# A change to a kernel

A Trainium2 kernel in Tile for eight cores. Each change is traced through the code before it is run; then its result is given, and at the end why.

## The inputs

From the reference program:

~~~python
kernel_name = 'mk_seq_preln_d2_jaxref_r8_ad51bc'
~~~

The reference program's inputs, by name, type and shape, before any split over the cores:

~~~text
L0_attn_x: bfloat16 [2, 1024, 128]
L0_attn_ln_gamma: bfloat16 [128]
L0_attn_ln_beta: bfloat16 [128]
L0_attn_w_qkv: bfloat16 [128, 3072]
L0_attn_w_out: bfloat16 [1024, 128]
L0_ffn_switch_w: bfloat16 [128, 8]
L0_ffn_switch_b: bfloat16 [8]
L0_ffn_w1: bfloat16 [8, 128, 512]
L0_ffn_b1: bfloat16 [8, 512]
L0_ffn_w2: bfloat16 [8, 512, 128]
L0_ffn_b2: bfloat16 [8, 128]
L1_attn_Wq: bfloat16 [128, 128]
L1_attn_bq: bfloat16 [128]
L1_attn_Wk: bfloat16 [128, 128]
L1_attn_bk: bfloat16 [128]
L1_attn_Wv: bfloat16 [128, 128]
L1_attn_bv: bfloat16 [128]
L1_attn_Wo: bfloat16 [128, 128]
L1_attn_bo: bfloat16 [128]
L1_ffn_W_r: bfloat16 [128, 128]
L1_ffn_W_k: bfloat16 [128, 128]
L1_ffn_W_v: bfloat16 [128, 128]
L1_ffn_mu_r: bfloat16 [128]
L1_ffn_mu_k: bfloat16 [128]
~~~

## The kernel

This version passes the check below. Parts that the changes do not touch are left out, as marked.

~~~python
import numpy as np
import ml_dtypes
from concourse import mybir, bass
from concourse.libnrt import get_dma_mask_from_physical, logical_to_physical_core_id
ACT = mybir.ActivationFunctionType
ALU = mybir.AluOpType
BF = mybir.dt.bfloat16
F32 = mybir.dt.float32
AX = mybir.AxisListType
POOL = mybir.EngineType.Pool
GROUPS = [list(range(8))]
HALVES = [[0, 1, 2, 3], [4, 5, 6, 7]]
EPS = 1e-5
def input_shard_spec():
    return {"L0_attn_x": ("core_a", None, None)}
def _bf(a):
    return np.ascontiguousarray(a, dtype=np.float32).astype(ml_dtypes.bfloat16)
def _rope_tables():
    inv = 1.0 / 10000.0 ** (np.arange(0, 64, 2, dtype=np.float32) / 64.0)
    pos = np.maximum(np.arange(1024, dtype=np.float32) - 1.0, 0.0)
    ang = inv[:, None] * pos[None, :]
    c, s = np.cos(ang), np.sin(ang)
# ... lines 23 to 56 left out
CHUNKS = [(0, 4), (4, 2), (6, 2)]
def kernel(tc, ins, outs):
    nc = tc.nc
    out = outs[0]
    V, S, G, T = nc.vector, nc.scalar, nc.gpsimd, nc.tensor
    x = ins["L0_attn_x"]
    NCH = len(CHUNKS)
# ... lines 64 to 67 left out
    sb = tc.alloc_tile_pool(name="sb", bufs=1)
    wk = tc.alloc_tile_pool(name="wk", bufs=3)
    psS = tc.alloc_tile_pool(name="psS", bufs=2, space=bass.MemoryType.PSUM)
    psV = tc.alloc_tile_pool(name="psV", bufs=1, space=bass.MemoryType.PSUM)
    psM = tc.alloc_tile_pool(name="psM", bufs=2, space=bass.MemoryType.PSUM)
    def mk(shape, dt, name):
        return sb.tile(shape, dt, name=name)
    def misc(shape, dt=F32):
        return psM.tile(shape, dt, tag="m", name="m")
    sched = tc.manual_schedule(
        engines={mybir.EngineType.PE, mybir.EngineType.Activation, mybir.EngineType.DVE}
# ... lines 79 to 87 left out
    W = mk([128, 3, 256], BF, "W")
# ... lines 89 to 106 left out
    for c, (m0, nm) in enumerate(CHUNKS):
# ... lines 108 to 114 left out
    WO = mk([128, 8, 128], BF, "WO")
# ... lines 116 to 121 left out
    W1 = mk([128, 8, 512], BF, "W1")
    nc.sync.dma_start(out=W1[:], in_=ins["L0_ffn_w1"].rearrange("e c f -> c e f"))
    B1 = mk([8, 512], BF, "B1")
# ... lines 125 to 142 left out
    def heat(n):
        d = psS.tile([128, 2, 512], F32, name="s")
        for _ in range(n):
            T.matmul(d[:, 0, :], warm[:, 0:128], warm[:], start=True, stop=True)
# ... lines 147 to 149 left out
    VT = mk([128, 8, 4, 65], BF, "VT")
    G.memset(VT[:, :, :, 64:65], 1.0)
    VX = mk([128, 8, 4, 128], BF, "VX")
# ... lines 153 to 177 left out
    def ln0_scale(h):
        for m in range(4 * h, 4 * h + 4):
            xz = xzs[m] = mk([128, 128], BF, f"xz{m}")
            V.tensor_scalar(xz[:], xa[:, m, :], mv[:, m, 0:1], rs[:, m:m + 1], ALU.subtract, ALU.mult)
# ... lines 182 to 191 left out
                S.activation(xnT[:, o], pf, ACT.Identity, bias=gbf[:, 1:2], scale=gbf[:, 0:1])
    QT = [mk([128, 1024], BF, f"QT{p}") for p in range(2)]
    KT = [mk([128, 1024], BF, f"KT{p}") for p in range(2)]
    def qk_proj(s, p, h, dst, early=True):
        o = slice(512 * h, 512 * h + 512)
        wa = W[:, s, 128 * p:128 * p + 128]
        wb = Wsw[:, s, 2 * p:2 * p + 2, :, :].rearrange("p h u c -> p (h u c)")
        t1 = wk.tile([128, 2, 512], BF, name="t1")
        a = psS.tile([128, 2, 512], F32, name="s")
        T.matmul(a[:, 0, :], wa, xnT[:, o], start=True, stop=True)
        T.matmul(a[:, 1, :], wb, xnT[:, o], start=True, stop=True)
        t0 = wk.tile([128, 2, 512], BF, name="t0")
        for i in range(2):
            S.copy(t0[:, i, :], a[:, i, :])
            V.tensor_mul(t1[:, i, :], t0[:, i, :], rope[:, i, o])
        V.tensor_add(dst[:, o], t1[:, 0, :], t1[:, 1, :])
    def qk_late(s, p, h, dst):
        o = slice(512 * h, 512 * h + 512)
        wa = W[:, s, 128 * p:128 * p + 128]
        wb = Wsw[:, s, 2 * p:2 * p + 2, :, :].rearrange("p h u c -> p (h u c)")
        t1 = wk.tile([128, 2, 512], BF, name="t1")
        for i, w in enumerate((wa, wb)):
            a = misc([128, 512])
            T.matmul(a[:], w, xnT[:, o], start=True, stop=True)
            V.tensor_mul(t1[:, i, :], a[:], rope[:, i, o])
            if i == 1:
                (V if (s, p, h) == (1, 0, 1) else G).tensor_add(dst[:, o], t1[:, 0, :], t1[:, 1, :])
            yield
    def v_proj(t2_, act=False):
        a = misc([128, 2, 256])
        for i in range(2):
            t = 2 * t2_ + i
            T.matmul(a[:, i, :], xnT[:, 128 * t:128 * t + 128], W[:, 2, :], start=True, stop=True)
        o = VT[:, 2 * t2_:2 * t2_ + 2, :, 0:64]
        i_ = a[:].rearrange("p t (h c) -> p t h c", h=4)
        if act:
            S.copy(o, i_)
        else:
            V.tensor_copy(o, i_)
# ... lines 231 to 233 left out
    ln0_scale(0)
    ln0_out(0)
    ln0_scale(1)
    qk_proj(0, 0, 0, QT[0], early=True)
    qk_proj(1, 0, 0, KT[0], early=True)
    ln0_out(1)
    v_proj(0, act=True)
    def rest_proj():
        yield from qk_late(1, 0, 1, KT[0])
        v_proj(1)
        yield
        v_proj(2)
        yield
        v_proj(3)
        yield
        for args in ((0, 1, 0, QT[1]), (1, 1, 0, KT[1]), (1, 1, 1, KT[1]), (0, 0, 1, QT[0]), (0, 1, 1, QT[1])):
            for _ in qk_late(*args):
                yield
                yield
    WT = mk([128, 7, 128], BF, "WT")
    colf = mk([128, 5], F32, "colf")
    swf = mk([128, 8], F32, "swf")
# ... lines 256 to 260 left out
    def consts():
        V.tensor_copy(ccf[:], ccst[:, 256:259])
        V.tensor_copy(amf[:], amask)
        V.tensor_copy(swf[:], sw[:])
        G.memset(onef[:], 1.0)
        V.tensor_copy(rowf[:], rows[:])
        for e in range(8):
            G.memset(iota[:, e:e + 1], float(e))
        yield
        for g0, g1 in ((0, 4), (4, 7)):
            pw = misc([128, 4, 128], BF)
            for i in range(g0, g1):
                T.transpose(pw[:, i - g0, :], Wraw[:, i, :], ident)
            V.tensor_copy(WT[:, g0:g1, :], pw[:, 0:g1 - g0, :])
            yield
        V.tensor_copy(colf[:], cols[:])
        yield
    def group_send(srcs, dst, dst_of):
        with tc.collective(replica_groups=GROUPS, shared_outs=[dst], sems=1, alternate_barrier_sems=True) as cc:
            (r,) = cc.sems
            for arm in tc.SwitchCoreId([POOL], n=128):
                me = arm.logical % 8
                base = arm.logical - me
                g0 = me - me % 4
                phys = [logical_to_physical_core_id(base + g0 + k, node_id_4=arm.node_id_4) for k in range(4)]
                masks = _masks4(arm.pa.phys, phys)
                cc.remote_dma_fused([
                    bass.RemoteDMATransfer(
                        srcs=[bass.Src(srcs(k))],
                        dsts=[bass.Dst(dst_of(me % 4, k), rid=arm.pa.rid, pnc=phys[k] % 8, write_sem=r.sem)],
                        dma_engine_mask=masks[k],
                    )
                    for k in range(4)
                ])
            cc.wait_inc(r, 16, acquire=[dst])
    def layer_norm(xt, n, o):
        s6 = wk.tile([128, 6], F32, name="s6")
        m2 = wk.tile([128, 2], F32, name="m2")
        r1 = wk.tile([128, 1], F32, name="r1")
        ve = wk.tile([128, 1], F32, name="ve")
        V.bn_stats(s6[0:n, :], xt)
        V.bn_aggr(m2[0:n, :], s6[0:n, :])
        V.tensor_scalar(ve[0:n, :], m2[0:n, 1:2], EPS, None, ALU.add)
        G.tensor_tensor(r1[0:n, :], ve[0:n, :], mhalf[0:n, 0:1], ALU.pow)
        V.tensor_scalar(o, xt, m2[0:n, 0:1], r1[0:n, 0:1], ALU.subtract, ALU.mult)
    def ln_steps(xt, n, o, extra=None):
        s6 = wk.tile([128, 6], F32, name="s6")
        m2 = wk.tile([128, 2], F32, name="m2")
        r1 = wk.tile([128, 1], F32, name="r1")
        ve = wk.tile([128, 1], F32, name="ve")
        V.bn_stats(s6[0:n, :], xt)
        V.bn_aggr(m2[0:n, :], s6[0:n, :])
        V.tensor_scalar(ve[0:n, :], m2[0:n, 1:2], EPS, None, ALU.add)
        G.tensor_tensor(r1[0:n, :], ve[0:n, :], mhalf[0:n, 0:1], ALU.pow)
        if extra:
            extra()
        yield
        V.tensor_scalar(o, xt, m2[0:n, 0:1], r1[0:n, 0:1], ALU.subtract, ALU.mult)
        yield
    RC = [[mk([128, 128 * nm], BF, f"R{c}{p}") for p in range(2)] for c, (m0, nm) in enumerate(CHUNKS)]
    def pipeline(work, scores, values, ready):
        i, q = 0, []
        while i < len(work) or q:
            if i < len(work) and ready(work[i]):
                q.append((work[i], scores(*work[i])))
                i += 1
                yield
                if len(q) < 3 and i < len(work) and ready(work[i]):
                    continue
            if q:
                w, pt = q.pop(0)
                values(*w, pt)
            yield
    def attn_all():
        pvs = {}
        def scores(c, p, u):
            m0, nm = CHUNKS[c]
            nq = 128 * nm
            per = 4 // nm
            s = psS.tile([128, 2, 512], F32, name="s")
            for i in range(per):
                t = per * u + i
                for a in range(2):
                    T.matmul(
                        s[:, a, nq * i:nq * i + nq], KT[p][64 * a:64 * a + 64, 128 * t:128 * t + 128],
                        QT[p][64 * a:64 * a + 64, 128 * m0:128 * m0 + nq],
                        start=True, stop=True, tile_position=(64 * a, 0), skip_group_check=True,
                    )
            pt = wk.tile([128, 2, per, nq], BF, name="pt")
            S.activation(pt[:].rearrange("p a i q -> p a (i q)"), s[:, :, 0:per * nq], ACT.Exp, scale=0.125)
            return pt
        def values(c, p, u, pt):
            m0, nm = CHUNKS[c]
            per = 4 // nm
            if u == 0:
                pvs[c, p] = [psV.tile([128, 4, 65], F32, name=f"pv{a}") for a in range(2)]
# ... lines 357 to 367 left out
            cx = wk.tile([128, 4, 2, 64], BF, name="cx")
            for a in range(2):
                rc = wk.tile([128, 4], F32, name="rc")
# ... lines 371 to 374 left out
            cf = cx[:].rearrange("p m a c -> p (m a c)")
            R = RC[c][p]
            group_send(lambda k: cf[32 * k:32 * k + 32, 0:128 * nm], R[:], lambda me, k: R[32 * me:32 * me + 32, :])
        work = [(c, p, u) for c in range(NCH) for p in range(2) for u in range(2 * CHUNKS[c][1])]
        yield from pipeline(work, scores, values, lambda w: True)
    x2 = [mk([32 * nm, 128], F32, f"x2{c}") for c, (m0, nm) in enumerate(CHUNKS)]
    pay = [mk([128, 34 * nm], BF, f"pay{c}") for c, (m0, nm) in enumerate(CHUNKS)]
    HT = [mk([128, 4, 34 * nm], BF, f"HT{c}") for c, (m0, nm) in enumerate(CHUNKS)]
    halo_src = mk([128, 2, 9], BF, "halo_src")
    G.memset(halo_src[:, :, 0:1], 0.0)
    def tail(c, idle):
        m0, nm = CHUNKS[c]
        n = 32 * nm
        def evac(o, i, alt):
            if idle and alt:
                S.copy(o, i)
            else:
                V.tensor_copy(o, i)
        cts = []
        for p in range(2):
            pt = misc([128, 4, 128], BF)
            for m in range(nm):
                T.transpose(pt[:, m, :], RC[c][p][:, 128 * m:128 * m + 128], ident)
            ct = wk.tile([128, 4, 4, 32], BF, name="ct")
            V.tensor_copy(
                ct[:, :, 0:nm, :].rearrange("p h m r -> p m h r"),
                pt[:, 0:nm, :].rearrange("p m (h r) -> p m h r", h=4),
            )
            cts.append(ct)
            yield
        po = misc([128, 128])
        for p in range(2):
            for hg in range(4):
                T.matmul(
                    po[0:n, :], cts[p][:, hg, 0:nm, :].rearrange("p m r -> p (m r)"), WO[:, 2 * hg + p, :],
                    start=(hg + p == 0), stop=(hg + p == 4), skip_group_check=True,
                )
        x1 = wk.tile([128, 128], F32, name="x1")[0:n, :]
        V.tensor_add(x1, po[0:n, :], xo[c][:])
        yield
        tt = wk.tile([128, 128], F32, name="tt")[0:n, :]
        yield from ln_steps(x1, n, tt)
        tb = wk.tile([128, 128], BF, name="tb")[0:n, :]
        V.tensor_copy(tb, tt)
        ptf = misc([128, 128])
        T.transpose(ptf[:, 0:n], tt, idf[0:n, 0:n])
        tTf = wk.tile([128, 128], F32, name="tTf")
        V.tensor_copy(tTf[:, 0:n], ptf[:, 0:n])
        yield
        pl = misc([128, 8])
        T.matmul(pl[0:n, :], tTf[:, 0:n], swf[:], start=True, stop=False)
        T.matmul(pl[0:n, :], onef[:, 0:n], rowf[:, 0:8], start=False, stop=True)
        lg = wk.tile([128, 8], F32, name="lg")[0:n, :]
        V.tensor_copy(lg, pl[0:n, :])
        mx = wk.tile([128, 8], F32, name="mx")[0:n, :]
        ix = wk.tile([128, 8], mybir.dt.uint32, name="ix")[0:n, :]
        V.max_with_indices(mx, ix, lg)
        ixf = wk.tile([128, 1], F32, name="ixf")[0:n, :]
        V.tensor_copy(ixf, ix[:, 0:1])
        mask = wk.tile([128, 8], BF, name="mask")[0:n, :]
        V.tensor_scalar(mask, iota[0:n, :], ixf, None, ALU.is_equal)
        yield
        dm = wk.tile([128, 8, 128], BF, name="dm")
        te = wk.tile([128, 8, 128], BF, name="te")
        for h in range(2):
            e0 = slice(4 * h, 4 * h + 4)
            V.tensor_mul(
                dm[0:n, e0, 0:n], ident[0:n, 0:n].unsqueeze(1).to_broadcast([n, 4, n]),
                mask[:, e0].unsqueeze(2).to_broadcast([n, 4, n]),
            )
        nm_ = wk.tile([128, 1], F32, name="nm")[0:n, :]
        V.tensor_scalar(nm_, mx[:, 0:1], -1.0, None, ALU.mult)
        yield
        pes = []
        for h in range(2):
            e0 = slice(4 * h, 4 * h + 4)
            pe = misc([128, 4, 128])
            T.matmul(pe[:, :, 0:n], tb, dm[0:n, e0, 0:n], start=True, stop=True)
            evac(te[:, e0, 0:n], pe[:, :, 0:n], h == 0)
            yield
        ex = wk.tile([128, 8], F32, name="ex")[0:n, :]
        den = wk.tile([128, 1], F32, name="den")[0:n, :]
        S.activation(ex, lg, ACT.Exp, bias=nm_, accum_out=den)
        pm = misc([8, 128], BF)
        T.transpose(pm[:, 0:n], mask, ident[0:n, 0:n])
        mT = wk.tile([8, 128], BF, name="mT")[:, 0:n]
        V.tensor_copy(mT, pm[:, 0:n])
        gate = wk.tile([128, 1], F32, name="gate")[0:n, :]
        V.reciprocal(gate, den)
        gm = wk.tile([128, 8], F32, name="gm")[0:n, :]
        V.tensor_scalar(gm, mask, gate, 0.5, ALU.mult, ALU.mult)
        yield
        gl = wk.tile([128, 4, 128], BF, name="gl")
        xhs, ths = [], []
        for h in range(2):
            ph = misc([128, 2, 128])
            for f2 in range(2):
                f = 2 * h + f2
                for e in range(8):
                    T.matmul(
                        ph[:, f2, 0:n], W1[:, e, 128 * f:128 * f + 128], te[:, e, 0:n], start=(e == 0), stop=False
                    )
                T.matmul(ph[:, f2, 0:n], B1[:, 128 * f:128 * f + 128], mT, start=False, stop=True)
                if f2 == 0:
                    yield
            xh = wk.tile([128, 2, 128], BF, name="xh")[:, :, 0:n]
            evac(xh, ph[:, :, 0:n], True)
            sq = wk.tile([128, 2, 128], BF, name="sq")[:, :, 0:n]
            V.tensor_mul(sq, xh, xh)
            V.tensor_scalar(sq, sq, 0.044715, 1.0, ALU.mult, ALU.add)
            V.tensor_mul(sq, sq, xh)
            yield
            th = wk.tile([128, 2, 128], BF, name="th")[:, :, 0:n]
            S.activation(th, sq, ACT.Tanh, scale=0.7978845608028654)
            xhs.append(xh)
            ths.append(th)
        pb = misc([128, 128])
        T.matmul(pb[0:n, :], mT, B2[:], start=True, stop=True)
        xc = x2[c][:]
        V.scalar_tensor_tensor(xc, pb[0:n, :], gate, x1, ALU.mult, ALU.add)
        for h in range(2):
            V.scalar_tensor_tensor(gl[:, 2 * h:2 * h + 2, 0:n], ths[h], 1.0, xhs[h], ALU.add, ALU.mult)
        yield
        for h in range(2):
            py = misc([128, 4, 128])
            for f in range(4):
                T.matmul(
                    py[0:n].rearrange("p e d -> p (e d)"), gl[:, f, 0:n], W2[:, 4 * h:4 * h + 4, f, :],
                    start=(f == 0), stop=(f == 3),
                )
            for e in range(4):
                V.scalar_tensor_tensor(xc, py[0:n, e, :], gm[:, 4 * h + e:4 * h + e + 1], xc, ALU.mult, ALU.add)
            yield
        x2b = wk.tile([128, 128], BF, name="x2b")[0:n, :]
        h2 = wk.tile([128, 128], BF, name="h2")[0:n, :]
        yield from ln_steps(xc, n, h2, lambda: V.tensor_copy(x2b, xc))
        pt = misc([128, 2, 128], BF)
        T.transpose(pt[:, 1, 0:n], x2b, ident[0:n, 0:n])
        T.transpose(pt[:, 0, 0:n], h2, ident[0:n, 0:n])
        pc = pay[c]
        evac(pc[:, 0:n], pt[:, 0, 0:n], True)
        hl = halo_src[:, :, m0 + 1:m0 + nm + 1]
        V.tensor_copy(hl, pt[:, :, 0:n].rearrange("p u (m r) -> p u m r", r=32)[:, :, :, 31])
        hs = wk.tile([128, 2, 4], F32, name="hs")[:, :, 0:nm]
        V.tensor_scalar(hs, halo_src[:, :, m0:m0 + nm], ccf[:, 0:1], None, ALU.mult)
        V.scalar_tensor_tensor(
            pc[:, n:n + 2 * nm].rearrange("p (u m) -> p u m", u=2), hl, ccf[:, 1:2], hs, ALU.mult, ALU.add
        )
        H = HT[c]
        group_send(lambda k: pc[:], H[:], lambda me, k: H[:, (me - k) % 4, :])
        yield
    Q4 = [mk([128, 4, 33 * nm], BF, f"Q4{c}") for c, (m0, nm) in enumerate(CHUNKS)]
    K1 = mk([128, 8, 128], BF, "K1")
    KA = mk([128, 8, 128], BF, "KA")
    KB = mk([128, 8, 128], BF, "KB")
    VM = mk([128, 8, 128], BF, "VM")
    VXv = VX[:].rearrange("p t a (g b d) -> p t a g b d", g=4, b=4)
    done = set()
    def prep(c, idle):
        m0, nm = CHUNKS[c]
        n = 32 * nm
        H = HT[c]
# ... lines 537 to 543 left out
            V.tensor_scalar(ko[:, 2:4], ki[:, 2:4], colf[:, 1:2], None, ALU.add)
        else:
            V.tensor_scalar(ko, ki, colf[:, 1:2], None, ALU.add)
        yield
        pq = misc([128, 4, 33])
        T.matmul(pq[:, 0:nm, 1:33], WT[:, 0, :], H[:, 0, 0:n], start=True, stop=True, skip_group_check=True)
        T.matmul(pq[:, 0:nm, 0], WT[:, 0, :], H[:, 3, n:n + nm], start=True, stop=True, skip_group_check=True)
        for a in range(4):
            V.tensor_scalar(
                Q4[c][:, a, :], pq[:, 0:nm, :].rearrange("p m r -> p (m r)"), colf[:, 0:1], amf[:, a:a + 1],
                ALU.add, ALU.mult,
            )
        yield
        V.tensor_mul(KA[:, ms, :], K1[:, ms, :], ccst[:, 0:128].unsqueeze(1).to_broadcast([128, nm, 128]))
        (V if idle else G).tensor_mul(
            KB[:, ms, :], K1[:, ms, :], ccst[:, 128:256].unsqueeze(1).to_broadcast([128, nm, 128])
        )
        yield
        pvv = misc([128, 4, 128])
        for m in range(nm):
            for s in range(4):
# ... lines 565 to 573 left out
        for a in range(4):
            V.tensor_copy(VXv[:, ms, a, :, a, :], Vv[:, :, :, a, :])
        done.add(c)
        yield
    nd = []
    started = set()
    def pv_mm(o, bank, quads, lhs, rhs, tp):
        st_ = any((bank, q) not in started for q in quads)
        started.update((bank, q) for q in quads)
        T.matmul(o, lhs, rhs, start=st_, stop=False, tile_position=tp, skip_group_check=True)
    left = {}
    def wait_window(c):
        while left.get(c, 1):
            yield
    def window_all():
        def chunks_of(c):
            m0, nm = CHUNKS[c]
            items = [(t, m) for t in range(m0 + nm) for m in range(max(t, m0), m0 + nm)]
            return [items[i:i + 3] for i in range(0, len(items), 3)]
# ... lines 593 to 601 left out
        def scores(c, ch, gp):
            m0, nm = CHUNKS[c]
            s = psS.tile([128, 2, 512], F32, name="s")
            sv = s[:, :, 0:396].rearrange("p g (a c) -> p g a c", a=4)
            for t, m, k, off in runs_of(ch):
                parts = [(K1, 33 * (m - m0), 33 * off, 33 * k)]
                if m == t:
                    q0 = 33 * (m - m0)
                    parts = [(KA, q0 + 1, 33 * off + 1, 32), (KB, q0, 33 * off, 1)]
                    if k > 1:
                        parts.append((K1, q0 + 33, 33 * off + 33, 33 * (k - 1)))
                for lhs, q0, o0, w in parts:
                    for gi in range(2):
                        g = 2 * gp + gi
                        T.matmul(
                            sv[:, gi, :, o0:o0 + w], lhs[32 * g:32 * g + 32, t, :],
                            Q4[c][32 * g:32 * g + 32, :, q0:q0 + w],
                            start=True, stop=True, tile_position=(32 * g, 0), skip_group_check=True,
                        )
            w = 33 * len(ch)
            pt = wk.tile([128, 2, 4, 99], BF, name="pt1")
            S.activation(pt[:, :, :, 0:w], sv[:, :, :, 0:w], ACT.Exp, scale=float(8.0 ** -0.5))
            return pt
        def values(c, ch, gp, pt):
            if not nd:
                nd.extend(psV.tile([128, 264], F32, name=f"pv{a}") for a in range(2))
# ... lines 628 to 643 left out
            left[c] -= 1
        work = [(c, ch, gp) for c in range(NCH) for ch in chunks_of(c) for gp in range(2)]
        left.update({c: sum(w[0] == c for w in work) for c in range(NCH)})
        yield from pipeline(work, scores, values, lambda w: w[0] in done)
    def masked(c):
        num, dnm = nd
        m0, nm = CHUNKS[c]
        for t in range(m0 + 1, 8):
            hi = min(t, m0 + nm)
            o = slice(33 * m0, 33 * hi)
            rhs = cst[:, 260:260 + 33 * (hi - m0)]
            pv_mm(num[:, o], 0, range(4), VM[:, t, :], rhs, None)
            pv_mm(dnm[:, o], 1, range(4), ones, rhs, None)
        yield
    bob = rows[:, 8:136]
    qd = [nc.sync, nc.scalar]
    def finish(c):
        yield from wait_window(c)
        num, dnm = nd
        m0, nm = CHUNKS[c]
        n, w = 32 * nm, 33 * nm
        o = slice(33 * m0, 33 * m0 + w)
        rd = wk.tile([128, 132], F32, name="rd")[:, 0:w]
        V.reciprocal(rd[0:64], dnm[64:128, o])
        V.reciprocal(rd[64:128], dnm[0:64, o])
        V.tensor_mul(rd, num[:, o], rd)
        rv = rd.rearrange("p (m r) -> p m r", r=33)
        c8 = wk.tile([128, 4], BF, name="c8")[:, 0:nm]
        V.tensor_scalar(c8, rv[:, :, 0], colf[:, 2:3], None, ALU.add)
        cT = wk.tile([128, 128], BF, name="cT")[:, 0:n]
        V.tensor_scalar(cT.rearrange("p (m r) -> p m r", r=32), rv[:, :, 1:33], colf[:, 2:3], None, ALU.add)
        h3T = wk.tile([128, 4, 33], BF, name="h3T")[:, 0:nm, :]
        yield
        p8 = misc([4, 128])[0:nm, :]
        T.matmul(p8, c8, WT[:, 3, :], start=True, stop=False)
        T.matmul(p8, HT[c][:, 3, n + nm:n + 2 * nm], ident, start=False, stop=False)
        T.matmul(p8, ones[0:1, 0:nm], bob, start=False, stop=True)
        px = misc([128, 128])[0:n, :]
        T.matmul(px, cT, WT[:, 3, :], start=True, stop=False)
        T.matmul(px, ones[0:1, 0:n], bob, start=False, stop=True)
        x8 = wk.tile([4, 128], F32, name="x8")[0:nm, :]
        V.tensor_copy(x8, p8)
        x3 = wk.tile([128, 128], F32, name="x3")[0:n, :]
        V.tensor_add(x3, px, x2[c][:])
        h3 = wk.tile([128, 128], BF, name="h3")[0:n, :]
        layer_norm(x3, n, h3)
        h8 = wk.tile([4, 128], BF, name="h8")[0:nm, :]
        layer_norm(x8, nm, h8)
        yield
        pt = misc([128, 128], BF)[:, 0:n]
        T.transpose(pt, h3, ident[0:n, 0:n])
        V.tensor_copy(h3T[:, :, 1:33], pt.rearrange("p (m r) -> p m r", r=32))
# ... lines 696 to 699 left out
            V.tensor_copy(h3T[:, 1:nm, 0], p8t[:, 1:nm])
        else:
            V.tensor_copy(h3T[:, :, 0], p8t)
        dx = wk.tile([128, 4, 32], BF, name="dx")[:, 0:nm, :]
        V.tensor_sub(dx, h3T[:, :, 1:33], h3T[:, :, 0:32])
        xr = wk.tile([128, 128], BF, name="xr")[:, 0:n]
        xk = wk.tile([128, 128], BF, name="xk")[:, 0:n]
        for dst, i in ((xk, 4), (xr, 3)):
            V.scalar_tensor_tensor(
                dst.rearrange("p (m r) -> p m r", r=32), dx, colf[:, i:i + 1], h3T[:, :, 0:32], ALU.mult, ALU.add
            )
        yield
        pk = misc([128, 128])[:, 0:n]
        T.matmul(pk, WT[:, 5, :], xk, start=True, stop=True)
        pr = misc([128, 128])[0:n, :]
        T.matmul(pr, xr, WT[:, 4, :], start=True, stop=True)
        rl = wk.tile([128, 128], F32, name="rl")[:, 0:n]
        V.tensor_scalar(rl, pk, 0.0, None, ALU.max)
        ka = wk.tile([128, 128], BF, name="ka")[:, 0:n]
        V.tensor_mul(ka, rl, rl)
        sg = wk.tile([128, 128], F32, name="sg")[0:n, :]
        S.activation(sg, pr, ACT.Tanh, scale=0.5)
        V.tensor_scalar(sg, sg, 0.5, 0.5, ALU.mult, ALU.add)
        yield
        pw = misc([128, 128])[0:n, :]
        T.matmul(pw, ka, WT[:, 6, :], start=True, stop=True)
        V.tensor_mul(sg, sg, pw)
        fin = mk([n, 128], BF, f"fin{c}")
        V.tensor_add(fin[:], sg, x3)
        yield
        allo = mk([n, 8, 128], BF, f"allo{c}")
        with tc.collective(replica_groups=GROUPS, shared_outs=[allo[:]], sems=1) as cc:
            (r,) = cc.sems
# ... lines 733 to 738 left out
            for b in range(2):
                (qd[i % 2] if c == NCH - 1 else nc.sync).dma_start(out=ov[b, m0 + m], in_=av[32 * m:32 * m + 32, b])
                i += 1
        yield
    def chain(*gs):
        for g in gs:
            yield from g
    def run(g):
        for _ in g:
            pass
    def weave(main, side, ratio=1):
        side_on = True
        for _ in main:
            for _ in range(ratio):
                if side_on and next(side, 1) == 1:
                    side_on = False
        return side
    def skip(n):
        for _ in range(n):
            yield
    def main():
        yield from attn_all()
        yield from window_all()
    sides = [
        (1, 1, rest_proj()),
        (26, 1, consts()),
        (40, 1, chain(tail(0, False), skip(7), prep(0, False))),
        (56, 1, chain(tail(1, True), skip(7), prep(1, True))),
        (72, 1, chain(tail(2, True), skip(7), prep(2, True), masked(0), finish(0), masked(1), finish(1), masked(2),
                     finish(2))),
    ]
    pos, live = 0, dict(enumerate(sides))
    m = main()
    on = True
    while on or live:
        if on and next(m, 1) == 1:
            on = False
        pos += 1
        for k, (start, every, g) in list(live.items()):
            if pos >= start and (pos - start) % every == 0 or not on:
                if next(g, 1) == 1:
                    del live[k]
    sched.__exit__(None, None, None)
    for pool in (psM, psV, psS, wk, sb):
        pool.release()
~~~

## The check

Each version is built for the chip and then run in the instruction-level simulator with its race detector on. The run must end, and the outputs must be finite and agree with the reference within bounds. A version can fail by a data race, a semaphore race, a deadlock, NaN or inf, wrong values, a read of memory that it has not written, or a refusal by the build. The simulator fills memory that was never written with NaN and refuses most reads of bytes that still belong to an earlier tile. Tile gives a tile its slot at its first write; tiles of one tag take their slots in the order in which the code first writes them, while other ready work may be reordered; a deadlock over slots is found when the kernel is built.

## Change 1, to the kernel above

~~~diff
--- before.py
+++ after.py
@@ -1,3 +1,4 @@
+import itertools
 import numpy as np
 import ml_dtypes
 from concourse import mybir, bass
@@ -72,6 +73,9 @@
     psM = tc.alloc_tile_pool(name="psM", bufs=2, space=bass.MemoryType.PSUM)
     def mk(shape, dt, name):
         return sb.tile(shape, dt, name=name)
+    count = itertools.count()
+    def tk(shape, dt, name):
+        return sb.tile(shape, dt, name=f"{name}_{next(count)}")
     def misc(shape, dt=F32):
         return psM.tile(shape, dt, tag="m", name="m")
     sched = tc.manual_schedule(
@@ -192,7 +196,9 @@
                 S.activation(xnT[:, o], pf, ACT.Identity, bias=gbf[:, 1:2], scale=gbf[:, 0:1])
     QT = [mk([128, 1024], BF, f"QT{p}") for p in range(2)]
     KT = [mk([128, 1024], BF, f"KT{p}") for p in range(2)]
-    def qk_proj(s, p, h, dst, early=True):
+    have = set()
+    def qk_proj(s, p, h, dst):
+        have.add((s, p, h))
         o = slice(512 * h, 512 * h + 512)
         wa = W[:, s, 128 * p:128 * p + 128]
         wb = Wsw[:, s, 2 * p:2 * p + 2, :, :].rearrange("p h u c -> p (h u c)")
@@ -205,7 +211,7 @@
             S.copy(t0[:, i, :], a[:, i, :])
             V.tensor_mul(t1[:, i, :], t0[:, i, :], rope[:, i, o])
         V.tensor_add(dst[:, o], t1[:, 0, :], t1[:, 1, :])
-    def qk_late(s, p, h, dst):
+    def qk_late(s, p, h, dst, ns):
         o = slice(512 * h, 512 * h + 512)
         wa = W[:, s, 128 * p:128 * p + 128]
         wb = Wsw[:, s, 2 * p:2 * p + 2, :, :].rearrange("p h u c -> p (h u c)")
@@ -215,8 +221,9 @@
             T.matmul(a[:], w, xnT[:, o], start=True, stop=True)
             V.tensor_mul(t1[:, i, :], a[:], rope[:, i, o])
             if i == 1:
+                have.add((s, p, h))
                 (V if (s, p, h) == (1, 0, 1) else G).tensor_add(dst[:, o], t1[:, 0, :], t1[:, 1, :])
-            yield
+            yield ns
     def v_proj(t2_, act=False):
         a = misc([128, 2, 256])
         for i in range(2):
@@ -234,22 +241,19 @@
     ln0_scale(0)
     ln0_out(0)
     ln0_scale(1)
-    qk_proj(0, 0, 0, QT[0], early=True)
-    qk_proj(1, 0, 0, KT[0], early=True)
+    qk_proj(0, 0, 0, QT[0])
+    qk_proj(1, 0, 0, KT[0])
     ln0_out(1)
     v_proj(0, act=True)
     def rest_proj():
-        yield from qk_late(1, 0, 1, KT[0])
-        v_proj(1)
-        yield
-        v_proj(2)
-        yield
-        v_proj(3)
-        yield
-        for args in ((0, 1, 0, QT[1]), (1, 1, 0, KT[1]), (1, 1, 1, KT[1]), (0, 0, 1, QT[0]), (0, 1, 1, QT[1])):
-            for _ in qk_late(*args):
-                yield
-                yield
+        yield from qk_late(1, 0, 1, KT[0], 450)
+        for i in range(1, 4):
+            v_proj(i)
+            yield 450
+        for args in ((0, 1, 0, QT[1]), (1, 1, 0, KT[1]), (1, 1, 1, KT[1])):
+            yield from qk_late(*args, 480)
+        for args in ((0, 0, 1, QT[0]), (0, 1, 1, QT[1])):
+            yield from qk_late(*args, 900)
     WT = mk([128, 7, 128], BF, "WT")
     colf = mk([128, 5], F32, "colf")
     swf = mk([128, 8], F32, "swf")
@@ -266,15 +270,15 @@
         V.tensor_copy(rowf[:], rows[:])
         for e in range(8):
             G.memset(iota[:, e:e + 1], float(e))
-        yield
+        yield 600
         for g0, g1 in ((0, 4), (4, 7)):
             pw = misc([128, 4, 128], BF)
             for i in range(g0, g1):
                 T.transpose(pw[:, i - g0, :], Wraw[:, i, :], ident)
             V.tensor_copy(WT[:, g0:g1, :], pw[:, 0:g1 - g0, :])
-            yield
+            yield 600
         V.tensor_copy(colf[:], cols[:])
-        yield
+        yield 600
     def group_send(srcs, dst, dst_of):
         with tc.collective(replica_groups=GROUPS, shared_outs=[dst], sems=1, alternate_barrier_sems=True) as cc:
             (r,) = cc.sems
@@ -294,43 +298,46 @@
                 ])
             cc.wait_inc(r, 16, acquire=[dst])
     def layer_norm(xt, n, o):
-        s6 = wk.tile([128, 6], F32, name="s6")
-        m2 = wk.tile([128, 2], F32, name="m2")
-        r1 = wk.tile([128, 1], F32, name="r1")
-        ve = wk.tile([128, 1], F32, name="ve")
+        s6 = tk([128, 6], F32, name="s6")
+        m2 = tk([128, 2], F32, name="m2")
+        r1 = tk([128, 1], F32, name="r1")
+        ve = tk([128, 1], F32, name="ve")
         V.bn_stats(s6[0:n, :], xt)
         V.bn_aggr(m2[0:n, :], s6[0:n, :])
         V.tensor_scalar(ve[0:n, :], m2[0:n, 1:2], EPS, None, ALU.add)
         G.tensor_tensor(r1[0:n, :], ve[0:n, :], mhalf[0:n, 0:1], ALU.pow)
         V.tensor_scalar(o, xt, m2[0:n, 0:1], r1[0:n, 0:1], ALU.subtract, ALU.mult)
     def ln_steps(xt, n, o, extra=None):
-        s6 = wk.tile([128, 6], F32, name="s6")
-        m2 = wk.tile([128, 2], F32, name="m2")
-        r1 = wk.tile([128, 1], F32, name="r1")
-        ve = wk.tile([128, 1], F32, name="ve")
+        s6 = tk([128, 6], F32, name="s6")
+        m2 = tk([128, 2], F32, name="m2")
+        r1 = tk([128, 1], F32, name="r1")
+        ve = tk([128, 1], F32, name="ve")
         V.bn_stats(s6[0:n, :], xt)
         V.bn_aggr(m2[0:n, :], s6[0:n, :])
         V.tensor_scalar(ve[0:n, :], m2[0:n, 1:2], EPS, None, ALU.add)
         G.tensor_tensor(r1[0:n, :], ve[0:n, :], mhalf[0:n, 0:1], ALU.pow)
         if extra:
             extra()
-        yield
+        yield 1500
         V.tensor_scalar(o, xt, m2[0:n, 0:1], r1[0:n, 0:1], ALU.subtract, ALU.mult)
-        yield
+        yield 450
     RC = [[mk([128, 128 * nm], BF, f"R{c}{p}") for p in range(2)] for c, (m0, nm) in enumerate(CHUNKS)]
-    def pipeline(work, scores, values, ready):
+    def pipeline(work, scores, values, ready, ns):
         i, q = 0, []
         while i < len(work) or q:
             if i < len(work) and ready(work[i]):
                 q.append((work[i], scores(*work[i])))
                 i += 1
-                yield
+                yield ns // 2
                 if len(q) < 3 and i < len(work) and ready(work[i]):
                     continue
             if q:
                 w, pt = q.pop(0)
                 values(*w, pt)
-            yield
+                yield ns // 2
+            else:
+                yield 100
+    sent = set()
     def attn_all():
         pvs = {}
         def scores(c, p, u):
@@ -375,8 +382,14 @@
             cf = cx[:].rearrange("p m a c -> p (m a c)")
             R = RC[c][p]
             group_send(lambda k: cf[32 * k:32 * k + 32, 0:128 * nm], R[:], lambda me, k: R[32 * me:32 * me + 32, :])
+            sent.add((c, p))
+        def ready(w):
+            c, p, u = w
+            m0, nm = CHUNKS[c]
+            need = {(0, p, m0 // 4), (0, p, (m0 + nm - 1) // 4), (1, p, ((u + 1) * (4 // nm) - 1) // 4)}
+            return need <= have
         work = [(c, p, u) for c in range(NCH) for p in range(2) for u in range(2 * CHUNKS[c][1])]
-        yield from pipeline(work, scores, values, lambda w: True)
+        yield from pipeline(work, scores, values, ready, 940)
     x2 = [mk([32 * nm, 128], F32, f"x2{c}") for c, (m0, nm) in enumerate(CHUNKS)]
     pay = [mk([128, 34 * nm], BF, f"pay{c}") for c, (m0, nm) in enumerate(CHUNKS)]
     HT = [mk([128, 4, 34 * nm], BF, f"HT{c}") for c, (m0, nm) in enumerate(CHUNKS)]
@@ -392,16 +405,19 @@
                 V.tensor_copy(o, i)
         cts = []
         for p in range(2):
+            while (c, p) not in sent:
+                yield 100
+            yield 3300
             pt = misc([128, 4, 128], BF)
             for m in range(nm):
                 T.transpose(pt[:, m, :], RC[c][p][:, 128 * m:128 * m + 128], ident)
-            ct = wk.tile([128, 4, 4, 32], BF, name="ct")
+            ct = tk([128, 4, 4, 32], BF, name="ct")
             V.tensor_copy(
                 ct[:, :, 0:nm, :].rearrange("p h m r -> p m h r"),
                 pt[:, 0:nm, :].rearrange("p m (h r) -> p m h r", h=4),
             )
             cts.append(ct)
-            yield
+        yield 900
         po = misc([128, 128])
         for p in range(2):
             for hg in range(4):
@@ -409,82 +425,84 @@
                     po[0:n, :], cts[p][:, hg, 0:nm, :].rearrange("p m r -> p (m r)"), WO[:, 2 * hg + p, :],
                     start=(hg + p == 0), stop=(hg + p == 4), skip_group_check=True,
                 )
-        x1 = wk.tile([128, 128], F32, name="x1")[0:n, :]
+        x1 = tk([128, 128], F32, name="x1")[0:n, :]
         V.tensor_add(x1, po[0:n, :], xo[c][:])
-        yield
-        tt = wk.tile([128, 128], F32, name="tt")[0:n, :]
+        yield 600
+        tt = tk([128, 128], F32, name="tt")[0:n, :]
         yield from ln_steps(x1, n, tt)
-        tb = wk.tile([128, 128], BF, name="tb")[0:n, :]
+        tb = tk([128, 128], BF, name="tb")[0:n, :]
         V.tensor_copy(tb, tt)
         ptf = misc([128, 128])
         T.transpose(ptf[:, 0:n], tt, idf[0:n, 0:n])
-        tTf = wk.tile([128, 128], F32, name="tTf")
+        tTf = tk([128, 128], F32, name="tTf")
         V.tensor_copy(tTf[:, 0:n], ptf[:, 0:n])
-        yield
+        yield 800
         pl = misc([128, 8])
         T.matmul(pl[0:n, :], tTf[:, 0:n], swf[:], start=True, stop=False)
         T.matmul(pl[0:n, :], onef[:, 0:n], rowf[:, 0:8], start=False, stop=True)
-        lg = wk.tile([128, 8], F32, name="lg")[0:n, :]
+        lg = tk([128, 8], F32, name="lg")[0:n, :]
         V.tensor_copy(lg, pl[0:n, :])
-        mx = wk.tile([128, 8], F32, name="mx")[0:n, :]
-        ix = wk.tile([128, 8], mybir.dt.uint32, name="ix")[0:n, :]
+        mx = tk([128, 8], F32, name="mx")[0:n, :]
+        ix = tk([128, 8], mybir.dt.uint32, name="ix")[0:n, :]
         V.max_with_indices(mx, ix, lg)
-        ixf = wk.tile([128, 1], F32, name="ixf")[0:n, :]
+        ixf = tk([128, 1], F32, name="ixf")[0:n, :]
         V.tensor_copy(ixf, ix[:, 0:1])
-        mask = wk.tile([128, 8], BF, name="mask")[0:n, :]
+        mask = tk([128, 8], BF, name="mask")[0:n, :]
         V.tensor_scalar(mask, iota[0:n, :], ixf, None, ALU.is_equal)
-        yield
-        dm = wk.tile([128, 8, 128], BF, name="dm")
-        te = wk.tile([128, 8, 128], BF, name="te")
+        yield 1300
+        dm = tk([128, 8, 128], BF, name="dm")
+        te = tk([128, 8, 128], BF, name="te")
         for h in range(2):
             e0 = slice(4 * h, 4 * h + 4)
             V.tensor_mul(
                 dm[0:n, e0, 0:n], ident[0:n, 0:n].unsqueeze(1).to_broadcast([n, 4, n]),
                 mask[:, e0].unsqueeze(2).to_broadcast([n, 4, n]),
             )
-        nm_ = wk.tile([128, 1], F32, name="nm")[0:n, :]
+        nm_ = tk([128, 1], F32, name="nm")[0:n, :]
         V.tensor_scalar(nm_, mx[:, 0:1], -1.0, None, ALU.mult)
-        yield
+        yield 900
         pes = []
         for h in range(2):
             e0 = slice(4 * h, 4 * h + 4)
             pe = misc([128, 4, 128])
             T.matmul(pe[:, :, 0:n], tb, dm[0:n, e0, 0:n], start=True, stop=True)
             evac(te[:, e0, 0:n], pe[:, :, 0:n], h == 0)
-            yield
-        ex = wk.tile([128, 8], F32, name="ex")[0:n, :]
-        den = wk.tile([128, 1], F32, name="den")[0:n, :]
+            yield 500
+        ex = tk([128, 8], F32, name="ex")[0:n, :]
+        den = tk([128, 1], F32, name="den")[0:n, :]
         S.activation(ex, lg, ACT.Exp, bias=nm_, accum_out=den)
         pm = misc([8, 128], BF)
         T.transpose(pm[:, 0:n], mask, ident[0:n, 0:n])
-        mT = wk.tile([8, 128], BF, name="mT")[:, 0:n]
+        mT = tk([8, 128], BF, name="mT")[:, 0:n]
         V.tensor_copy(mT, pm[:, 0:n])
-        gate = wk.tile([128, 1], F32, name="gate")[0:n, :]
+        gate = tk([128, 1], F32, name="gate")[0:n, :]
         V.reciprocal(gate, den)
-        gm = wk.tile([128, 8], F32, name="gm")[0:n, :]
+        gm = tk([128, 8], F32, name="gm")[0:n, :]
         V.tensor_scalar(gm, mask, gate, 0.5, ALU.mult, ALU.mult)
-        yield
-        gl = wk.tile([128, 4, 128], BF, name="gl")
+        yield 700
+        gl = tk([128, 4, 128], BF, name="gl")
         xhs, ths = [], []
         for h in range(2):
-            ph = misc([128, 2, 128])
-            for f2 in range(2):
-                f = 2 * h + f2
-                for e in range(8):
-                    T.matmul(
-                        ph[:, f2, 0:n], W1[:, e, 128 * f:128 * f + 128], te[:, e, 0:n], start=(e == 0), stop=False
-                    )
-                T.matmul(ph[:, f2, 0:n], B1[:, 128 * f:128 * f + 128], mT, start=False, stop=True)
-                if f2 == 0:
-                    yield
-            xh = wk.tile([128, 2, 128], BF, name="xh")[:, :, 0:n]
-            evac(xh, ph[:, :, 0:n], True)
-            sq = wk.tile([128, 2, 128], BF, name="sq")[:, :, 0:n]
+            xh = tk([128, 2, 128], BF, name="xh")[:, :, 0:n]
+            for fs in ((0, 1),) if idle else ((0,), (1,)):
+                ph = misc([128, 2, 128])
+                for f2 in fs:
+                    f = 2 * h + f2
+                    for e in range(8):
+                        T.matmul(
+                            ph[:, f2, 0:n], W1[:, e, 128 * f:128 * f + 128], te[:, e, 0:n], start=(e == 0), stop=False
+                        )
+                    T.matmul(ph[:, f2, 0:n], B1[:, 128 * f:128 * f + 128], mT, start=False, stop=True)
+                fs_ = slice(fs[0], fs[-1] + 1)
+                evac(xh[:, fs_], ph[:, fs_, 0:n], True)
+                if fs == (0,):
+                    yield 900
+            sq = tk([128, 2, 128], BF, name="sq")[:, :, 0:n]
             V.tensor_mul(sq, xh, xh)
             V.tensor_scalar(sq, sq, 0.044715, 1.0, ALU.mult, ALU.add)
             V.tensor_mul(sq, sq, xh)
-            yield
-            th = wk.tile([128, 2, 128], BF, name="th")[:, :, 0:n]
+            yield 1500
+            th = tk([128, 2, 128], BF, name="th")[:, :, 0:n]
             S.activation(th, sq, ACT.Tanh, scale=0.7978845608028654)
             xhs.append(xh)
             ths.append(th)
@@ -494,7 +512,8 @@
         V.scalar_tensor_tensor(xc, pb[0:n, :], gate, x1, ALU.mult, ALU.add)
         for h in range(2):
             V.scalar_tensor_tensor(gl[:, 2 * h:2 * h + 2, 0:n], ths[h], 1.0, xhs[h], ALU.add, ALU.mult)
-        yield
+        yield 1500
+        xd = tk([128, 128], F32, name="xd")[0:n, :]
         for h in range(2):
             py = misc([128, 4, 128])
             for f in range(4):
@@ -502,11 +521,18 @@
                     py[0:n].rearrange("p e d -> p (e d)"), gl[:, f, 0:n], W2[:, 4 * h:4 * h + 4, f, :],
                     start=(f == 0), stop=(f == 3),
                 )
-            for e in range(4):
-                V.scalar_tensor_tensor(xc, py[0:n, e, :], gm[:, 4 * h + e:4 * h + e + 1], xc, ALU.mult, ALU.add)
-            yield
-        x2b = wk.tile([128, 128], BF, name="x2b")[0:n, :]
-        h2 = wk.tile([128, 128], BF, name="h2")[0:n, :]
+            for i in range(4):
+                e = 4 * h + i
+                if e == 1:
+                    V.tensor_scalar(xd, py[0:n, i, :], gm[:, e:e + 1], None, ALU.mult)
+                else:
+                    o = xd if i % 2 else xc
+                    V.scalar_tensor_tensor(o, py[0:n, i, :], gm[:, e:e + 1], o, ALU.mult, ALU.add)
+            if h == 0:
+                yield 1000
+        V.tensor_add(xc, xc, xd)
+        x2b = tk([128, 128], BF, name="x2b")[0:n, :]
+        h2 = tk([128, 128], BF, name="h2")[0:n, :]
         yield from ln_steps(xc, n, h2, lambda: V.tensor_copy(x2b, xc))
         pt = misc([128, 2, 128], BF)
         T.transpose(pt[:, 1, 0:n], x2b, ident[0:n, 0:n])
@@ -515,14 +541,14 @@
         evac(pc[:, 0:n], pt[:, 0, 0:n], True)
         hl = halo_src[:, :, m0 + 1:m0 + nm + 1]
         V.tensor_copy(hl, pt[:, :, 0:n].rearrange("p u (m r) -> p u m r", r=32)[:, :, :, 31])
-        hs = wk.tile([128, 2, 4], F32, name="hs")[:, :, 0:nm]
+        hs = tk([128, 2, 4], F32, name="hs")[:, :, 0:nm]
         V.tensor_scalar(hs, halo_src[:, :, m0:m0 + nm], ccf[:, 0:1], None, ALU.mult)
         V.scalar_tensor_tensor(
             pc[:, n:n + 2 * nm].rearrange("p (u m) -> p u m", u=2), hl, ccf[:, 1:2], hs, ALU.mult, ALU.add
         )
         H = HT[c]
         group_send(lambda k: pc[:], H[:], lambda me, k: H[:, (me - k) % 4, :])
-        yield
+        yield 3600
     Q4 = [mk([128, 4, 33 * nm], BF, f"Q4{c}") for c, (m0, nm) in enumerate(CHUNKS)]
     K1 = mk([128, 8, 128], BF, "K1")
     KA = mk([128, 8, 128], BF, "KA")
@@ -544,7 +570,7 @@
             V.tensor_scalar(ko[:, 2:4], ki[:, 2:4], colf[:, 1:2], None, ALU.add)
         else:
             V.tensor_scalar(ko, ki, colf[:, 1:2], None, ALU.add)
-        yield
+        yield 400
         pq = misc([128, 4, 33])
         T.matmul(pq[:, 0:nm, 1:33], WT[:, 0, :], H[:, 0, 0:n], start=True, stop=True, skip_group_check=True)
         T.matmul(pq[:, 0:nm, 0], WT[:, 0, :], H[:, 3, n:n + nm], start=True, stop=True, skip_group_check=True)
@@ -553,12 +579,12 @@
                 Q4[c][:, a, :], pq[:, 0:nm, :].rearrange("p m r -> p (m r)"), colf[:, 0:1], amf[:, a:a + 1],
                 ALU.add, ALU.mult,
             )
-        yield
+        yield 400
         V.tensor_mul(KA[:, ms, :], K1[:, ms, :], ccst[:, 0:128].unsqueeze(1).to_broadcast([128, nm, 128]))
         (V if idle else G).tensor_mul(
             KB[:, ms, :], K1[:, ms, :], ccst[:, 128:256].unsqueeze(1).to_broadcast([128, nm, 128])
         )
-        yield
+        yield 400
         pvv = misc([128, 4, 128])
         for m in range(nm):
             for s in range(4):
@@ -574,7 +600,7 @@
         for a in range(4):
             V.tensor_copy(VXv[:, ms, a, :, a, :], Vv[:, :, :, a, :])
         done.add(c)
-        yield
+        yield 400
     nd = []
     started = set()
     def pv_mm(o, bank, quads, lhs, rhs, tp):
@@ -584,7 +610,8 @@
     left = {}
     def wait_window(c):
         while left.get(c, 1):
-            yield
+            yield 100
+        yield 400
     def window_all():
         def chunks_of(c):
             m0, nm = CHUNKS[c]
@@ -644,7 +671,8 @@
             left[c] -= 1
         work = [(c, ch, gp) for c in range(NCH) for ch in chunks_of(c) for gp in range(2)]
         left.update({c: sum(w[0] == c for w in work) for c in range(NCH)})
-        yield from pipeline(work, scores, values, lambda w: w[0] in done)
+        yield from pipeline(work, scores, values, lambda w: w[0] in done, 760)
+    masked_done = set()
     def masked(c):
         num, dnm = nd
         m0, nm = CHUNKS[c]
@@ -654,26 +682,29 @@
             rhs = cst[:, 260:260 + 33 * (hi - m0)]
             pv_mm(num[:, o], 0, range(4), VM[:, t, :], rhs, None)
             pv_mm(dnm[:, o], 1, range(4), ones, rhs, None)
-        yield
+        masked_done.add(c)
+        yield 300
     bob = rows[:, 8:136]
     qd = [nc.sync, nc.scalar]
     def finish(c):
         yield from wait_window(c)
+        while c not in masked_done:
+            yield 100
         num, dnm = nd
         m0, nm = CHUNKS[c]
         n, w = 32 * nm, 33 * nm
         o = slice(33 * m0, 33 * m0 + w)
-        rd = wk.tile([128, 132], F32, name="rd")[:, 0:w]
+        rd = tk([128, 132], F32, name="rd")[:, 0:w]
         V.reciprocal(rd[0:64], dnm[64:128, o])
         V.reciprocal(rd[64:128], dnm[0:64, o])
         V.tensor_mul(rd, num[:, o], rd)
         rv = rd.rearrange("p (m r) -> p m r", r=33)
-        c8 = wk.tile([128, 4], BF, name="c8")[:, 0:nm]
+        c8 = tk([128, 4], BF, name="c8")[:, 0:nm]
         V.tensor_scalar(c8, rv[:, :, 0], colf[:, 2:3], None, ALU.add)
-        cT = wk.tile([128, 128], BF, name="cT")[:, 0:n]
+        cT = tk([128, 128], BF, name="cT")[:, 0:n]
         V.tensor_scalar(cT.rearrange("p (m r) -> p m r", r=32), rv[:, :, 1:33], colf[:, 2:3], None, ALU.add)
-        h3T = wk.tile([128, 4, 33], BF, name="h3T")[:, 0:nm, :]
-        yield
+        h3T = tk([128, 4, 33], BF, name="h3T")[:, 0:nm, :]
+        yield 2200
         p8 = misc([4, 128])[0:nm, :]
         T.matmul(p8, c8, WT[:, 3, :], start=True, stop=False)
         T.matmul(p8, HT[c][:, 3, n + nm:n + 2 * nm], ident, start=False, stop=False)
@@ -681,15 +712,15 @@
         px = misc([128, 128])[0:n, :]
         T.matmul(px, cT, WT[:, 3, :], start=True, stop=False)
         T.matmul(px, ones[0:1, 0:n], bob, start=False, stop=True)
-        x8 = wk.tile([4, 128], F32, name="x8")[0:nm, :]
+        x8 = tk([4, 128], F32, name="x8")[0:nm, :]
         V.tensor_copy(x8, p8)
-        x3 = wk.tile([128, 128], F32, name="x3")[0:n, :]
+        x3 = tk([128, 128], F32, name="x3")[0:n, :]
         V.tensor_add(x3, px, x2[c][:])
-        h3 = wk.tile([128, 128], BF, name="h3")[0:n, :]
+        h3 = tk([128, 128], BF, name="h3")[0:n, :]
         layer_norm(x3, n, h3)
-        h8 = wk.tile([4, 128], BF, name="h8")[0:nm, :]
+        h8 = tk([4, 128], BF, name="h8")[0:nm, :]
         layer_norm(x8, nm, h8)
-        yield
+        yield 2600
         pt = misc([128, 128], BF)[:, 0:n]
         T.transpose(pt, h3, ident[0:n, 0:n])
         V.tensor_copy(h3T[:, :, 1:33], pt.rearrange("p (m r) -> p m r", r=32))
@@ -700,33 +731,33 @@
             V.tensor_copy(h3T[:, 1:nm, 0], p8t[:, 1:nm])
         else:
             V.tensor_copy(h3T[:, :, 0], p8t)
-        dx = wk.tile([128, 4, 32], BF, name="dx")[:, 0:nm, :]
+        dx = tk([128, 4, 32], BF, name="dx")[:, 0:nm, :]
         V.tensor_sub(dx, h3T[:, :, 1:33], h3T[:, :, 0:32])
-        xr = wk.tile([128, 128], BF, name="xr")[:, 0:n]
-        xk = wk.tile([128, 128], BF, name="xk")[:, 0:n]
+        xr = tk([128, 128], BF, name="xr")[:, 0:n]
+        xk = tk([128, 128], BF, name="xk")[:, 0:n]
         for dst, i in ((xk, 4), (xr, 3)):
             V.scalar_tensor_tensor(
                 dst.rearrange("p (m r) -> p m r", r=32), dx, colf[:, i:i + 1], h3T[:, :, 0:32], ALU.mult, ALU.add
             )
-        yield
+        yield 1200
         pk = misc([128, 128])[:, 0:n]
         T.matmul(pk, WT[:, 5, :], xk, start=True, stop=True)
         pr = misc([128, 128])[0:n, :]
         T.matmul(pr, xr, WT[:, 4, :], start=True, stop=True)
-        rl = wk.tile([128, 128], F32, name="rl")[:, 0:n]
+        rl = tk([128, 128], F32, name="rl")[:, 0:n]
         V.tensor_scalar(rl, pk, 0.0, None, ALU.max)
-        ka = wk.tile([128, 128], BF, name="ka")[:, 0:n]
+        ka = tk([128, 128], BF, name="ka")[:, 0:n]
         V.tensor_mul(ka, rl, rl)
-        sg = wk.tile([128, 128], F32, name="sg")[0:n, :]
+        sg = tk([128, 128], F32, name="sg")[0:n, :]
         S.activation(sg, pr, ACT.Tanh, scale=0.5)
         V.tensor_scalar(sg, sg, 0.5, 0.5, ALU.mult, ALU.add)
-        yield
+        yield 900
         pw = misc([128, 128])[0:n, :]
         T.matmul(pw, ka, WT[:, 6, :], start=True, stop=True)
         V.tensor_mul(sg, sg, pw)
         fin = mk([n, 128], BF, f"fin{c}")
         V.tensor_add(fin[:], sg, x3)
-        yield
+        yield 500
         allo = mk([n, 8, 128], BF, f"allo{c}")
         with tc.collective(replica_groups=GROUPS, shared_outs=[allo[:]], sems=1) as cc:
             (r,) = cc.sems
@@ -739,45 +770,38 @@
             for b in range(2):
                 (qd[i % 2] if c == NCH - 1 else nc.sync).dma_start(out=ov[b, m0 + m], in_=av[32 * m:32 * m + 32, b])
                 i += 1
-        yield
+        yield 100
+    def main():
+        yield from attn_all()
+        yield from window_all()
     def chain(*gs):
         for g in gs:
             yield from g
-    def run(g):
-        for _ in g:
-            pass
-    def weave(main, side, ratio=1):
-        side_on = True
-        for _ in main:
-            for _ in range(ratio):
-                if side_on and next(side, 1) == 1:
-                    side_on = False
-        return side
-    def skip(n):
-        for _ in range(n):
-            yield
-    def main():
-        yield from attn_all()
-        yield from window_all()
-    sides = [
-        (1, 1, rest_proj()),
-        (26, 1, consts()),
-        (40, 1, chain(tail(0, False), skip(7), prep(0, False))),
-        (56, 1, chain(tail(1, True), skip(7), prep(1, True))),
-        (72, 1, chain(tail(2, True), skip(7), prep(2, True), masked(0), finish(0), masked(1), finish(1), masked(2),
-                     finish(2))),
-    ]
-    pos, live = 0, dict(enumerate(sides))
-    m = main()
-    on = True
-    while on or live:
-        if on and next(m, 1) == 1:
-            on = False
-        pos += 1
-        for k, (start, every, g) in list(live.items()):
-            if pos >= start and (pos - start) % every == 0 or not on:
-                if next(g, 1) == 1:
-                    del live[k]
+    sides = [[0, g] for g in (
+        chain(rest_proj(), consts(), tail(0, False), prep(0, False)),
+        chain(tail(1, True), prep(1, True)),
+        chain(tail(2, True), prep(2, True), masked(0), masked(1), masked(2)),
+        finish(0),
+        finish(1),
+        finish(2),
+    )]
+    clock, m = 0, main()
+    while m or sides:
+        if m:
+            d = next(m, None)
+            if d is None:
+                m = None
+            else:
+                clock += d
+        if not m and sides:
+            clock = max(clock, min(s[0] for s in sides))
+        for s in list(sides):
+            if s[0] <= clock:
+                d = next(s[1], None)
+                if d is None:
+                    sides.remove(s)
+                else:
+                    s[0] = clock + d
     sched.__exit__(None, None, None)
     for pool in (psM, psV, psS, wk, sb):
         pool.release()
~~~

### Trace

1. Hunks in order.
 - `itertools`, `tk`: `sb` tiles (bufs=1) under unique names.
 - `have`: filled by `qk_proj` and `qk_late`. `rest_proj`, `consts` and the other generators now yield nanosecond counts.
 - `layer_norm`, `ln_steps`, `tail`, `finish`: tiles move from `wk` (bufs=3) to `tk`.
 - `pipeline` takes `ns`; `attn_all` gains `ready` and `sent`; `tail` polls `sent`.
 - The yield after each `ct` tile becomes one `yield 900` after both, and a `yield 3300` now stands ahead of each. `ph` (psM, tag `m`) is taken once per half when not idle. The new `xd` splits the expert sum.
 - `masked_done` is added, and `finish` waits on it.
 - The driver becomes a clock over six side generators.

2. Tiles. Does a renamed tile lose a reader? Each `tk` call returns a fresh tile, held in the same local and written before use as before, so the old rotation over three slots disappears for these. Space: three tails now hold six `ct` instead of three (+3072 B), six each of `xh`, `sq`, `th` instead of three (+4608 B), three `xd` (+1536 B) and more tiny norm tiles. Growth is about 10 KiB of roughly 208. The full total cannot be formed, since many tiles are left out. The printed ones, such as `W1` 8192 B, `VX` 8192 B and four QT/KT of 2048 B, leave it well short.

3. `ph` and psM's two slots. Formerly `ph` was held across a yield. Now, idle: `fs=(0,1)`, both halves are written, evacuated, then a yield. Not idle: `(0,)` writes `ph[:,0]`, reads `ph[:,0:1]`, yields; a new tile writes `ph[:,1]` and reads `ph[:,1:2]`. Nothing unwritten is read. In `finish`, `p8`/`px` and `pk`/`pr` are pairs whose readers come before the next yield. No printed `m` tile survives a yield, so interleaving more generators cannot strand a slot.

4. `xd` arithmetic. h=0: e=0 to xc, e=1 writes xd, e=2 to xc, e=3 to xd. h=1: e=4, 6 to xc and e=5, 7 to xd. Then `V.tensor_add(xc, xc, xd)` precedes `ln_steps(xc, ...)`. Eight terms, each once. Each operation has at most one PSUM tensor input, which the Trainium skill allows VectorE.

5. Driver, first trips. Does `values` read VT before `v_proj` writes it, as `ready` does not test V? Main steps 470. Clock 470: scores u0, side step 1. 940: u1, step 2 (`have` gains (1,0,1)). 1410: u2, `v_proj(1)`. 1880: values u0, `v_proj(2)`. 2350: scores u3, `v_proj(3)`. 2820: values u1. Values u2, the first to need t=2, is emitted later, so V precedes it.

6. QT/KT. (0,1,0) enters at 3760, (1,1,0) at 5640, (1,1,1) at 7520, (0,0,1) at 9400, (0,1,1) at 11280. Unit 8 (p=1, u=0) is scored with clock at 6580, after the first two; unit 12 comes near 10340. Chunk 1's unit 16 comes near 14100. `ready` never blocks, and would anyway. At most three `pt` are queued, as bufs=3 allows.

7. Are constants emitted before the tails that use them, now on other chains? `consts` runs 12220 to 15040. `tail(1)` first passes its `sent` wait at 19740 (unit 19), and `swf` is used later still. Good.

8. halo_src: `tail(c)` reads column m0, which `tail(c-1)` writes; could the concurrent tails swap?
 - Tail 0 begins at 15980 just after (0,1) is sent; transposes at 19740 and 23500, `x1` at 24440, stats 25380, mask 28670, `dm` 30080. Attention ends at 30080 and the clock then moves by 100. The rest leads to h=0 f=0 at 32680, th at 35080, `py` at 38980, normalise 41480, halo about 41980.
 - Tail 1: 23500, 27260, `x1` 28200, then about 33280 for `dm`, 35880 for `ph`, 40380 for `py`, halo about 43380.
 - Tail 2: transposes 30580 and 33880, `dm` near 39480, `py` near 46580, halo near 49580.
 Columns 4 and 6 are therefore written in emission order before their reads. The margin between tails 0 and 1 is only about 1400, but it is a build-time count and deterministic.

9. `num, dnm = nd` in `masked`: can it be empty? `prep(0)` starts near 45580 and adds to `done` near 46780; the window's first `values` follows three scores, about 47920. Tail 2's send plus 3600 puts `prep(2)` near 53180 and `masked(0)` near 54800. `nd` is filled, both `gp` halves of chunk 0 have been emitted, and the other preps (about 46780 and 48180) are complete, so all of VM is written. A late `start=True` clearing live quadrants has the same order to guard it; the quads in `values` are left out.

10. `finish(c)`: `wait_window` plus `masked_done`. Chunk 0's window ends near 53600, masked near 54800, so all adds into its columns are emitted before the reciprocal. Finishes 0, 1, 2 reach their sends near 62000, 67000 and 75000, in order and alike on every core. The six attention sends precede the three tail sends, so the alternating barrier semaphores see one common sequence.

11. Termination and yields. No printed bare `yield` is left, so `d is None` in the driver means only that a generator has ended. Once main ends, the clock jumps to the earliest side; pollers only wait on `sent`, `left` and `masked_done`, all set by then or by a live chain. Lines left out of `prep`, `values` and `finish` are unchanged and not judged.

12. Weighing. No fault found. The riskiest access is `halo_src[:, :, m0:m0 + nm]` in `tail(1)`, closed by the clock (`s[0] = clock + d`) that emits tail 0's write of column 4 first. The forecast is a pass.

Verdict before the run: it passes the check (chance of passing: 85 in 100).

### Result

The version passed the check.

## Why change 1 passed

A near version read memory that it had not written, or went out of bounds:

~~~text
concourse.bass_interp.WorkerFailure: Worker process crashed during simulation: 1 (exit code 1), 2 (exit code 1), 3 (exit code 1), 4 (exit code 1), 5 (exit code 1), 6 (exit code 1), 7 (exit code 1), 8 (exit code 1)
Worker 1 raised RuntimeError: Attempt to read data for sbuf tensor KT1_204 (id: 39) accessed memory that's uninitialized
(The other workers' errors are in this exception's `raised`, and on stderr.)
~~~

From that version to this one:

~~~diff
--- before.py
+++ after.py
@@ -197,5 +197,7 @@
     QT = [mk([128, 1024], BF, f"QT{p}") for p in range(2)]
     KT = [mk([128, 1024], BF, f"KT{p}") for p in range(2)]
-    def qk_proj(s, p, h, dst, early=True):
+    have = set()
+    def qk_proj(s, p, h, dst):
+        have.add((s, p, h))
         o = slice(512 * h, 512 * h + 512)
         wa = W[:, s, 128 * p:128 * p + 128]
@@ -210,5 +212,5 @@
             V.tensor_mul(t1[:, i, :], t0[:, i, :], rope[:, i, o])
         V.tensor_add(dst[:, o], t1[:, 0, :], t1[:, 1, :])
-    def qk_late(s, p, h, dst):
+    def qk_late(s, p, h, dst, ns):
         o = slice(512 * h, 512 * h + 512)
         wa = W[:, s, 128 * p:128 * p + 128]
@@ -220,6 +222,7 @@
             V.tensor_mul(t1[:, i, :], a[:], rope[:, i, o])
             if i == 1:
+                have.add((s, p, h))
                 (V if (s, p, h) == (1, 0, 1) else G).tensor_add(dst[:, o], t1[:, 0, :], t1[:, 1, :])
-            yield 640
+            yield ns
     def v_proj(t2_, act=False):
         a = misc([128, 2, 256])
@@ -239,15 +242,17 @@
     ln0_out(0)
     ln0_scale(1)
-    qk_proj(0, 0, 0, QT[0], early=True)
-    qk_proj(1, 0, 0, KT[0], early=True)
+    qk_proj(0, 0, 0, QT[0])
+    qk_proj(1, 0, 0, KT[0])
     ln0_out(1)
     v_proj(0, act=True)
     def rest_proj():
-        yield from qk_late(1, 0, 1, KT[0])
+        yield from qk_late(1, 0, 1, KT[0], 450)
         for i in range(1, 4):
             v_proj(i)
-            yield 640
-        for args in ((0, 1, 0, QT[1]), (1, 1, 0, KT[1]), (1, 1, 1, KT[1]), (0, 0, 1, QT[0]), (0, 1, 1, QT[1])):
-            yield from qk_late(*args)
+            yield 450
+        for args in ((0, 1, 0, QT[1]), (1, 1, 0, KT[1]), (1, 1, 1, KT[1])):
+            yield from qk_late(*args, 480)
+        for args in ((0, 0, 1, QT[0]), (0, 1, 1, QT[1])):
+            yield from qk_late(*args, 900)
     WT = mk([128, 7, 128], BF, "WT")
     colf = mk([128, 5], F32, "colf")
@@ -379,6 +384,11 @@
             group_send(lambda k: cf[32 * k:32 * k + 32, 0:128 * nm], R[:], lambda me, k: R[32 * me:32 * me + 32, :])
             sent.add((c, p))
+        def ready(w):
+            c, p, u = w
+            m0, nm = CHUNKS[c]
+            need = {(0, p, m0 // 4), (0, p, (m0 + nm - 1) // 4), (1, p, ((u + 1) * (4 // nm) - 1) // 4)}
+            return need <= have
         work = [(c, p, u) for c in range(NCH) for p in range(2) for u in range(2 * CHUNKS[c][1])]
-        yield from pipeline(work, scores, values, lambda w: True, 940)
+        yield from pipeline(work, scores, values, ready, 940)
     x2 = [mk([32 * nm, 128], F32, f"x2{c}") for c, (m0, nm) in enumerate(CHUNKS)]
     pay = [mk([128, 34 * nm], BF, f"pay{c}") for c, (m0, nm) in enumerate(CHUNKS)]
~~~

The weak point is emission order. Tile tracks dependencies through each tile's access history, so a read emitted before its write gets no dependency on it. The weave must therefore put `qk_late(1, 1, 0, KT[1])` ahead of the first p=1 scores, unit 8.

Unit 8 is the fifteenth main step, emitted at clock 6580. In the near version, `yield 640` against main steps of 470 lets the side advance only every 940. Its steps fall at 470, 1410, 2350 and so on. `QT[1]`'s first half is written at 6110, but `KT[1]`'s only at 7990. With `lambda w: True`, unit 8 read an unwritten `KT[1]`, which fits the message's `KT1_204`.

Here `yield 450` gives one side step per main step for the first five. `KT[1]`'s halves are then written at 5640 and 7520, ahead of unit 8 (6580) and unit 12 (10340). `return need <= have` makes the order independent of those numbers, because in `qk_late` `have.add((s, p, h))` sits next to the `tensor_add` it announces, with no yield between them. On this schedule the gate never blocks. Whether either edit alone suffices was not run.

The deciding rule comes from the driver code together with Tile's dependency tracking. The message confirms the unwritten read.

On a chip. No chip run of this version is shown, and a pass in the simulator leaves that open.

The trace in hindsight. The forecast was right. Step 6 decided it: its clocks for `QT`, `KT` and units 8, 12 and 16 recount exactly.

Late clocks slip because the window's main steps are 380 once chunk 0 is ready:
- Step 8, "halo near 49580": 50200.
- Step 9, "48180": `prep(1)` finishes at 49440. "near 53180": `prep(2)` starts at 54000. "masked(0) near 54800": 57040.
- Step 10, "masked near 54800": 57040. "near 62000, 67000 and 75000": the finishes send at 65400, 68000 and 74340.

Every order claimed survives. Steps 9 and 10 leaned on left-out lines of `prep` and `values`. The pass settles, for the simulator, the open doubts on space, `start=True` and collective order.

To carry over. When fixed interleaving is replaced by estimated times, replay the clock to the first read of each buffer that a side generator fills. Check for a gate on what has actually been emitted, set beside the write.
